# A change to a kernel

A Trainium2 kernel in raw Bass. Each change is traced through the code before it is run; then its result is given, and at the end why.

## The inputs

From the reference program:

~~~python
kernel_name = 'mk_decoder_preln_d2_seqx_r4_e1f229'
~~~

The reference program's inputs, by name, type and shape:

~~~text
x: float32 [8, 512, 256]
ctx_1024: float32 [8, 64, 256]
mask_Bx1xSxS2_bk1: bool [8, 1, 512, 64]
L0_attn_w_q: float32 [256, 1024]
L0_attn_w_k: float32 [256, 1024]
L0_attn_w_v: float32 [256, 1024]
L0_attn_w_proj: float32 [1024, 256]
L0_attn_b_proj: float32 [256]
L0_attn_ln_gamma: float32 [256]
L0_attn_ln_beta: float32 [256]
L0_xattn_Wq: float32 [256, 256]
L0_xattn_bq: float32 [256]
L0_xattn_Wk: float32 [256, 256]
L0_xattn_bk: float32 [256]
L0_xattn_Wv: float32 [256, 256]
L0_xattn_bv: float32 [256]
L0_ffn_W1: float32 [8, 1024, 256]
L0_ffn_b1: float32 [8, 1024]
L0_ffn_W2: float32 [8, 256, 1024]
L0_ffn_b2: float32 [8, 256]
L1_attn_gate_norm_w: float32 [256]
L1_attn_gate_in_norm_w: float32 [256]
L1_attn_gate_w: float32 [8, 256]
L1_attn_gp_norm_w: float32 [8, 256]
L1_attn_gp_w: float32 [8, 1024, 256]
L1_attn_dp_norm_w: float32 [8, 512]
L1_attn_dp_w: float32 [8, 256, 512]
L1_xattn_Wq: float32 [256, 256]
L1_xattn_bq: float32 [256]
L1_xattn_Wk: float32 [256, 256]
L1_xattn_bk: float32 [256]
L1_xattn_Wv: float32 [256, 256]
L1_xattn_bv: float32 [256]
L1_xattn_Wo: float32 [256, 256]
L1_xattn_bo: float32 [256]
L1_ffn_w1: float32 [1024, 256]
L1_ffn_b1: float32 [1024]
L1_ffn_w2: float32 [256, 1024]
L1_ffn_b2: float32 [256]
~~~

## The kernel

This version passes the check below. Parts that the changes do not touch are left out, as marked.

~~~python
from contextlib import ExitStack
import numpy as np
import concourse.bass as bass
from concourse import mybir
F32 = mybir.dt.float32
F16 = mybir.dt.float16
BF16 = mybir.dt.bfloat16
I32 = mybir.dt.int32
U32 = mybir.dt.uint32
U8 = mybir.dt.uint8
ALU = mybir.AluOpType
ACT = mybir.ActivationFunctionType
# ... lines 13 to 17 left out
B, S, D = 8, 512, 256
# ... lines 19 to 141 left out
def self_attention(core, x, w_q, w_k, w_v, w_proj, b_proj, gamma, beta):
# ... lines 143 to 152 left out
    with ExitStack() as ctx:
# ... lines 154 to 212 left out
        VALUES = {1: (1, 0), 3: (1, 1), 5: (1, 2), 7: (1, 3), 12: (0, 0), 13: (0, 1), 14: (0, 2), 15: (0, 3)}
# ... lines 214 to 216 left out
        in_order = []
        for h in range(H):
            in_order.append(("qk", h))
            if h == TURN_ROWS:
                in_order += [("rows", c) for c in range(DC)]
            in_order.append(("proj", h) if h % 2 == 0 else ("turn", h))
            if h in VALUES:
                in_order.append(("v", VALUES[h]))
        bank_of = {job: n % 2 for n, job in enumerate(in_order)}
        st_bank = lambda n: ST + (1 if n == H * KT - 1 else n % 3)
        st_free = {H * KT - 1: 2, 1: 2}
        with nc.Block() as block:
# ... lines 229 to 267 left out
            def _(pe):
# ... lines 269 to 308 left out
                def rows(c, pair):
                    s = c % 2
                    if pair == 0:
# ... lines 312 to 315 left out
                    for j in (2 * pair, 2 * pair + 1):
# ... lines 317 to 411 left out
                for pair, (half, t) in enumerate(FIRST_V):
                    rows(0, pair)
# ... lines 414 to 525 left out
            def _(dve):
# ... lines 527 to 555 left out
                def row_max(c, pair):
                    dve.wait_ge(row_full, 1)
                    dve.sem_inc(row_full, -1)
                    nc.vector.tensor_reduce(top[:, c % 2, 2 * pair:2 * pair + 2], ps[:, ROW:ROW + 2, :], AX.X,
                                            ALU.max).then_inc(row_taken, 1)
                    if pair % 2:
# ... lines 562 to 707 left out
                for pair, (half, t) in enumerate(FIRST_V):
                    row_max(0, pair)
# ... lines 710 to 815 left out
        self.core, self.bank = core, bank
# ... lines 817 to 841 left out
    def turn_chunk(self, c, bank=None):
        nc, ps, bank = self.core.nc, self.core.ps, self.bank if bank is None else bank
# ... lines 844 to 850 left out
    def chunk_out(self, act, c, bank=None):
# ... lines 852 to 855 left out
class GateRows:
    E, K = 8, 2
    SEQUENCES = (3, B - 3)
# ... lines 859 to 864 left out
        E, K, T = self.E, self.K, self.ROOM_T
# ... lines 866 to 872 left out
        self.probs, self.hot, self.before = (sb(n, [P, T, E]) for n in ("probs", "hot", "before"))
# ... lines 874 to 955 left out
    def slots(self, dve, h, bank, bank_free=None):
        nc, ps, E, n = self.core.nc, self.core.ps, self.E, self.TILES[h]
        N = n * E
        place, before, hot, sums = (x[:, 0:n] for x in (self.place, self.before, self.hot, self.sums))
        dve.wait_ge(self.counts_full, 1)
        dve.sem_inc(self.counts_full, -1)
        upto_count = ps[:, bank, 0:N].rearrange("p (t e) -> p t e", e=E)
        tile_count = ps[:, bank, N:2 * N].rearrange("p (t e) -> p t e", e=E)
        for e in range(E):
            nc.vector.tensor_tensor_scan(before[:, :, e], self.ones_col[:, 0:n], tile_count[:, :, e], 0.0, ALU.mult, ALU.add)
        dve.drain()
        nc.vector.tensor_tensor(self.carry[:, h + 1, :], self.carry[:, h, :], before[:, n - 1, :], ALU.add)
        dve.drain()
        nc.vector.tensor_tensor(before, before, tile_count, ALU.subtract)
        dve.drain()
        last = nc.vector.tensor_tensor(place, before, upto_count, ALU.add)
        if bank_free is not None:
            last.then_inc(bank_free, 1)
        dve.drain()
        nc.vector.tensor_tensor(place, place, self.each(self.carry[:, h, :], n), ALU.add)
        dve.drain()
        nc.vector.tensor_scalar(hot, place, float(self.ROOM), None, ALU.is_le)
        nc.vector.tensor_scalar(place, place, -1.0, None, ALU.add)
        dve.drain()
        nc.vector.tensor_tensor(place, place, self.each(self.base[:], n), ALU.add)
        dve.drain()
        nc.vector.tensor_tensor(place, place, hot, ALU.mult)
        dve.drain()
        for i in range(self.K):
            nc.vector.tensor_tensor(self.kept[i][:, 0:n], self.kept[i][:, 0:n], place, ALU.mult)
            dve.drain()
            nc.vector.tensor_reduce(sums, self.kept[i][:, 0:n], AX.X, ALU.add)
            dve.drain()
            nc.vector.tensor_scalar(self.slot[:, i, self.tiles(h)], sums, float(self.ROWS), None, ALU.add)
            dve.drain()
        dve.drain().then_inc(self.slots_made, 1)
# ... lines 992 to 1000 left out
def middle(core, gate, context, w_q, b_q, w_k, b_k, w_v, b_v, w_1, b_1, w_2, b_2, gate_norm, gate_in_norm, gate_w):
# ... lines 1002 to 1006 left out
    BANKS, EARLY = 8, 6
    E = gate.E
    VALUES, ROOTS, QUANTISE, GATES = 1, 2, 3, 4
    GATE_STEPS = GATES
    EARLY_PARTS = len(gate.SEQUENCES) - 1
    CHOICE = [sum(gate.SEQUENCES[:h + 1]) - 1 + GATES for h in range(EARLY_PARTS)]
    ps16 = lambda i: ps[:, i, :].bitcast(BF16)
    with ExitStack() as ctx:
# ... lines 1015 to 1051 left out
        g_v, g_a = sbg("v", [P, TT, D]), sbg("a", [P, 2, TT, D])
        g_r, g_rT = sbg("r", [P, TT, D], BF16), sbg("rT", [P, TT, DC, P], BF16)
        g_junk = sbg("junk", [P, TT * D], BF16)
        ones = sbg("ones", [P, P])
        gw, gw_below = sbg("gw", [E, D]), sbg("gw_below", [E, D])
        gw_sum, gw_mean = sbg("gw_sum", [P, 1]), sbg("gw_mean", [P, 1])
        half_up, half_down = sbg("half_up", [P, 1]), sbg("half_down", [P, 1])
        gwT = sbg("gwT", [P, DC, E], BF16)
        up, minus_up = sbg("up", [P, 1]), sbg("minus_up", [P, 1])
        semg = lambda name: core.sem(f"gate_{name}", ctx)
        gate_loaded = core.sem("gate_loaded")
        gw_part, gw_total, gw_round, gw_turned = (semg(n) for n in ("gw_part", "gw_total", "gw_round", "gw_turned"))
        v_ready, squared, per_made, u_made, zeros_made = (semg(n) for n in ("v_ready", "squared", "per_made", "u_made", "zeros_made"))
        r_made, r_turned, r_out, gates_full = (semg(n) for n in ("r_made", "r_turned", "r_out", "gates_full"))
        a_used = semg("a_used")
        loaded, b_loaded = lasting("loaded"), lasting("b_loaded")
        w_loaded, w_used, b1_used = [sem("w_loaded0"), sem("w_loaded1")], sem("w_used"), sem("b1_used")
        over = AcrossMax(core, ctx, "c_over", 3, 6, 7)
        free = [sem(f"free{i}") for i in range(BANKS)]
        w_round, v_made = sem("w_round"), sem("v_made")
        pre_full, pre_out, v_full, cols_full, cols_out = (
            sem(n) for n in ("pre_full", "pre_out", "v_full", "cols_full", "cols_out"))
        normed, rows_made, rows_turned, rows_out = (sem(n) for n in ("normed", "rows_made", "rows_turned", "rows_out"))
        sc_full, less_top, exp_pe, exp_dve = (sem(n) for n in ("sc_full", "less_top", "exp_pe", "exp_dve"))
        pT_full, pT_out, av_full = sem("pT_full"), sem("pT_out"), sem("av_full")
        f_normed, f_made, f_turned, f_out = (sem(n) for n in ("f_normed", "f_made", "f_turned", "f_out"))
        w2T_full, w2T_out, b1_set = sem("w2T_full"), sem("w2T_out"), sem("b1_set")
        pair_full, pair_out, wT_full, wT_out = (sem(n) for n in ("pair_full", "pair_out", "wT_full", "wT_out"))
        outT_full, outT_out, back_full = sem("outT_full"), sem("outT_out"), sem("back_full")
        early = ["c0", "c1", "cols", "gw", "wq", "k0", "k1"] + [f"v{i}" for i in range(B // 2)] + ["wk0", "wk1", "bk", "gwT"]
        early += ["rows00", "rows01", "scores0", "rows10", "rows11"]
        early_bank = {job: n % EARLY for n, job in enumerate(early)}
        in_order = []
        for b in range(B + GATE_STEPS):
            if b < B:
                in_order += [("pT", b), ("w2T", b, 0), ("w2T", b, 1)]
            if 1 <= b <= B:
                in_order += [("f_rows", b - 1, 0), ("f_rows", b - 1, 1)]
            if b + 1 < B:
                in_order += [("scores", b + 1)]
            if b < B:
                in_order += [("w2T", b, 2), ("w2T", b, 3), ("av", b, 0), ("av", b, 1)]
            if 0 <= b - GATES < B:
# ... lines 1095 to 1104 stand in the diff
                in_order += [("pair", b, 1)]
            if b + 2 < B:
                in_order += [("rows", b + 2, 0), ("rows", b + 2, 1)]
            if b < B:
                in_order += [("wT", b)]
            if 0 <= b - QUANTISE < B:
                in_order += [("gate_rows", b - QUANTISE)]
        bank_of = {job: n % BANKS for n, job in enumerate(in_order)}
        with nc.Block() as block:
            @block.sync
            def _(sp):
                sp.dma_start(c_rows[:], context.rearrange("b s d -> (b s) d").rearrange("(t p) d -> p t d", p=P)).then_inc(loaded, 16)
                for i, src in enumerate((w_q, w_k, w_v)):
                    sp.dma_start(w[:, i], src.rearrange("(c p) n -> p c n", p=P)).then_inc(loaded, 16)
                for dst, src in ((bq_col, b_q), (bk_col, b_k)):
                    for c in range(DC):
                        sp.dma_start(dst[:, c:c + 1], src[c * P:(c + 1) * P].unsqueeze(1)).then_inc(loaded, 16)
                sp.dma_start(bv_row[:], row_of(b_v)).then_inc(loaded, 16)
                sp.dma_start(gw[:], gate_w).then_inc(gate_loaded, 16)
                sp.dma_start(norm1[:], row_of(gate_norm)).then_inc(gate_loaded, 16)
                sp.dma_start(norm2[:], row_of(gate_in_norm)).then_inc(gate_loaded, 16)
                sp.dma_start(b1_rows[:], b_1.rearrange("g (c p) -> (g c) p", p=P)).then_inc(b_loaded, 16)
                sp.dma_start(b2_rows[:], b_2.rearrange("g (c p) -> (g c) p", p=P)).then_inc(b_loaded, 16)
                for g in range(B):
                    if g >= 2:
                        sp.wait_ge(w_used, 1)
                        sp.sem_inc(w_used, -1)
                    sp.dma_start(w2[:, g % 2], w_2[g].rearrange("(c p) o -> p c o", p=P)).then_inc(w_loaded[g % 2], 16)
                    sp.dma_start(w1[:, g % 2, :, 0:D], w_1[g].rearrange("(c p) h -> p c h", p=P)).then_inc(w_loaded[g % 2], 16)
                    if g == 1:
                        zeros = outT[:].rearrange("p c s -> p (c s)")
                        sp.wait_ge(zeros_made, 1)
                        sp.sem_inc(zeros_made, -1)
                        for e in range(E):
                            sp.dma_start(gate.inbox[e * gate.ROOM:(e + 1) * gate.ROOM, :].rearrange("(p t) d -> p (t d)", p=P),
                                         zeros).then_inc(gate.zeroed, 16)
                        sp.dma_start(gate.outbox[gate.ROWS:gate.ROWS + 1, :], zeros[0:1, 0:D]).then_inc(gate.zeroed, 16)
                sp.wait_ge(w_used, 2)
                sp.sem_inc(w_used, -2)
                sp.wait_ge(loaded, 16 * 9)
                sp.wait_ge(b_loaded, 16 * 2)
                sp.wait_ge(gate_loaded, 16 * 3)
            @block.gpsimd
# ... lines 1148 to 1165 left out
            def _(pe):
                def take(bank):
                    pe.wait_ge(free[bank], 1)
                    pe.sem_inc(free[bank], -1)
# ... lines 1170 to 1228 left out
                def pair(g, m):
                    bank = bank_of["pair", g, m]
                    if m == 0:
                        pe.wait_ge(w2T_out, 4)
                        pe.sem_inc(w2T_out, -4)
                        pe.wait_ge(b1_set, 1)
                        pe.sem_inc(b1_set, -1)
                    take(bank)
                    for c in range(FC):
                        last = nc.tensor.matmul(ps[:, bank, 0:D + 1], w2T[:, c, m * P:(m + 1) * P], w1[:, g % 2, c, :],
                                                start=(c == 0), stop=(c == FC - 1))
                    last.then_inc(pair_full, 1)
# ... lines 1241 to 1294 left out
                for bank in range(BANKS):
                    pe.sem_inc(free[bank], 1)
# ... lines 1297 to 1340 left out
                for m in range(DC):
                    take(early_bank[f"wk{m}"])
                    for c in range(DC):
                        last = nc.tensor.matmul(ps[:, early_bank[f"wk{m}"], :], wqT[:, c, m * P:(m + 1) * P], kT[:, c, :],
                                                start=(c == 0), stop=(c == DC - 1))
                    last.then_inc(pre_full, 1)
                take(early_bank["bk"])
                for c in range(DC):
                    last = nc.tensor.matmul(ps[0:1, early_bank["bk"], :], bq_col[:, c:c + 1], kT[:, c, :],
                                            start=(c == 0), stop=(c == DC - 1))
                last.then_inc(pre_full, 1)
                pe.wait_ge(gw_round, 1)
                pe.sem_inc(gw_round, -1)
                take(early_bank["gwT"])
                for c in range(DC):
                    last = nc.tensor.transpose(ps[:, early_bank["gwT"], c * E:(c + 1) * E], gw[:, c * P:(c + 1) * P], ident[0:E, 0:E])
                last.then_inc(gw_turned, 1)
                for c in range(DC):
                    rows(0, c, early_bank[f"rows0{c}"])
                pe.wait_ge(pre_out, DC + 1)
                pe.sem_inc(pre_out, -(DC + 1))
                scores(0, early_bank["scores0"])
                for c in range(DC):
                    rows(1, c, early_bank[f"rows1{c}"])
                pe.wait_ge(v_made, 1)
                pe.sem_inc(v_made, -1)
                for b in range(B + GATE_STEPS):
                    if b < B:
                        turn_weights(b)
                        turn_w2(b, 0)
                        turn_w2(b, 1)
                    if 1 <= b <= B:
                        for c in range(DC):
                            f_rows(b - 1, c)
                    if b + 1 < B:
                        scores(b + 1, bank_of["scores", b + 1])
                    if b < B:
                        turn_w2(b, 2)
                        turn_w2(b, 3)
                        values(b, 0)
                        values(b, 1)
                    if 0 <= b - GATES < B:
                        gates(b - GATES)
# ... lines 1384 to 1397 stand in the diff
                    if b < B:
                        pair(b, 1)
                    if b + 2 < B:
                        for c in range(DC):
                            rows(b + 2, c, bank_of["rows", b + 2, c])
                    if b < B:
                        turn_pair(b)
                    if 0 <= b - QUANTISE < B:
                        gate_rows(b - QUANTISE)
                for bank in range(BANKS):
                    take(bank)
            @block.scalar
            def _(act):
                def early_out(dst, src, job, column=None):
                    act.wait_ge(pre_full, 1)
                    act.sem_inc(pre_full, -1)
                    if column is None:
                        nc.scalar.activation(dst, src, ACT.Copy).then_inc(free[early_bank[job]], 1)
                    else:
                        nc.scalar.activation(dst, src, ACT.Identity, bias=column).then_inc(free[early_bank[job]], 1)
                    act.drain().then_inc(pre_out, 1)
                def normalise(b):
                    for t in range(TT):
                        n = b * TT + t
                        nc.scalar.activation(xn[:, t, :], X[:, n, :], ACT.Identity, scale=ln.rstd[:, n:n + 1], bias=shift[:, n:n + 1])
                    act.drain().then_inc(rows_made, 1)
                def f_normalise(b):
                    act.wait_ge(f_normed, 1)
                    act.sem_inc(f_normed, -1)
                    for t in range(TT):
                        nc.scalar.activation(f_xn[:, t, :], X[:, b * TT + t, :], ACT.Identity, scale=f_ln.rstd[:, t:t + 1],
                                             bias=f_shift[:, t:t + 1])
                    act.drain().then_inc(f_made, 1)
                def rows_turned_out(c, bank):
                    act.wait_ge(rows_turned, 1)
                    act.sem_inc(rows_turned, -1)
                    nc.scalar.activation(xnT[:, c, :], ps[:, bank, :], ACT.Copy).then_inc(free[bank], 1)
                    act.drain().then_inc(rows_out, 1)
                def f_rows_out(b, c):
                    bank = bank_of["f_rows", b, c]
                    act.wait_ge(f_turned, 1)
                    act.sem_inc(f_turned, -1)
                    nc.scalar.activation(f_xnT[:, c, :], ps[:, bank, :], ACT.Copy).then_inc(free[bank], 1)
# ... lines 1441 to 1449 left out
                def weights_out(b):
# ... lines 1451 to 1453 left out
                    nc.scalar.activation(probsT[:], ps[0:SK, bank, :], ACT.Copy).then_inc(free[bank], 1)
                    act.drain().then_inc(pT_out, 1)
                def w2_out(g, i):
# ... lines 1457 to 1459 left out
                    nc.scalar.activation(w2T[:, 2 * i:2 * i + 2, :].rearrange("p c h -> p (c h)"), ps[:, bank, :],
                                         ACT.Copy).then_inc(free[bank], 1)
                    act.drain().then_inc(w2T_out, 1)
                def pair_turned(g, m):
                    bank = bank_of["pair", g, m]
# ... lines 1465 to 1467 left out
                    nc.scalar.activation(bias[:, g % 2, m:m + 1], ps[:, bank, D:D + 1], ACT.Identity,
                                         bias=b2_col[:, g * DC + m:g * DC + m + 1]).then_inc(free[bank], 1)
# ... lines 1470 to 1473 left out
                def wT_turned(g):
# ... lines 1475 to 1477 left out
                    nc.scalar.activation(wT[:].rearrange("p c h -> p (c h)"), ps[:, bank, :], ACT.Copy).then_inc(free[bank], 1)
                    act.drain().then_inc(wT_out, 1)
                def outputs_out(b, m):
# ... lines 1481 to 1483 left out
                    nc.scalar.activation(outT[:, m, :], ps[:, bank, :], ACT.Identity, bias=bias[:, b % 2, m:m + 1]).then_inc(free[bank], 1)
                    act.drain().then_inc(outT_out, 1)
                def experts_rows(b):
                    for t in range(TT):
                        n = b * TT + t
                        nc.scalar.activation(gate.u[:, n, :], X[:, n, :], ACT.Identity, scale=u_factor[:, b % 2, t:t + 1],
                                             bias=u_shift[:, b % 2, t:t + 1])
                    act.drain().then_inc(u_made, 1)
# ... lines 1492 to 1500 left out
                    a = g_a[:, b % 2]
                    for t in range(TT):
                        nc.scalar.activation(a[:, t, :], a[:, t, :], ACT.Identity, scale=per[:, b % 2, t:t + 1], bias=up[:])
                    act.drain()
                    nc.scalar.activation(g_r[:].rearrange("p t d -> p (t d)"), a.rearrange("p t d -> p (t d)"), ACT.Identity,
                                         bias=minus_up[:])
                    act.drain().then_inc(r_made, 1)
                    act.drain().then_inc(a_used, 1)
                def gate_rows_out(b):
                    bank = bank_of["gate_rows", b]
                    act.wait_ge(r_turned, 1)
                    act.sem_inc(r_turned, -1)
                    nc.scalar.activation(g_rT[:].rearrange("p t c q -> p (t c q)"), ps16(bank), ACT.Copy).then_inc(free[bank], 1)
                    act.drain().then_inc(r_out, 1)
                act.wait_ge(loaded, 16 * 9)
                for c in range(DC):
                    early_out(cT[:, c, :], ps[:, early_bank[f"c{c}"], :], f"c{c}")
                act.wait_ge(cols_full, 1)
                act.sem_inc(cols_full, -1)
                cols = early_bank["cols"]
                nc.scalar.activation(b1_col[:], ps[:, cols, 0:B * FC], ACT.Copy)
                nc.scalar.activation(b2_col[:], ps[:, cols, B * FC:B * (FC + DC)], ACT.Copy).then_inc(free[cols], 1)
                act.drain().then_inc(cols_out, 1)
                early_out(wqT[:].rearrange("p c n -> p (c n)"), ps[:, early_bank["wq"], :], "wq")
                for m in range(DC):
                    early_out(kT[:, m, :], ps[:, early_bank[f"k{m}"], :], f"k{m}", bk_col[:, m:m + 1])
                for m in range(DC):
                    early_out(wk_all[:, m, :], ps[:, early_bank[f"wk{m}"], :], f"wk{m}")
                early_out(bk_row[:], ps[0:1, early_bank["bk"], :], "bk")
                act.wait_ge(normed, 1)
                act.sem_inc(normed, -1)
                normalise(0)
                for c in range(DC):
                    rows_turned_out(c, early_bank[f"rows0{c}"])
                normalise(1)
                powers(0)
                for c in range(DC):
                    rows_turned_out(c, early_bank[f"rows1{c}"])
                normalise(2)
                for b in range(B + GATE_STEPS):
                    if b < B:
                        weights_out(b)
                        w2_out(b, 0)
                        w2_out(b, 1)
# ... lines 1545 to 1550 stand in the diff
                    if b + 1 < B:
                        powers(b + 1)
                    if b == B:
                        square(b - ROOTS)
                    if b == 1:
                        act.wait_ge(gate.zeroed, 16 * (E + 1))
# ... lines 1557 to 1562 stand in the diff
                        square(b - ROOTS)
                    if 0 <= b - QUANTISE < B:
                        quantise(b - QUANTISE)
                    if 0 <= b - ROOTS and b < B:
                        square(b - ROOTS)
                    if b < B:
                        pair_turned(b, 1)
# ... lines 1570 to 1577 stand in the diff
                    if 0 <= b - QUANTISE < B:
# ... lines 1579 to 1585 stand in the diff
            @block.vector
            def _(dve):
                def statistics(b):
                    for n in range(b * TT, (b + 1) * TT):
                        nc.vector.bn_stats(ln.stats[:, n, :], X[:, n, :])
                def less_maximum(bank):
                    dve.wait_ge(sc_full, 1)
                    dve.sem_inc(sc_full, -1)
                    rows = ps[:, bank, 0:TT * SK].rearrange("p (t k) -> p t k", k=SK)
                    nc.vector.tensor_reduce(top[:], rows, AX.X, ALU.max)
                    dve.drain()
                    nc.vector.tensor_tensor(probs[:], rows, top[:].unsqueeze(2).broadcast_to([P, TT, SK]),
                                            ALU.subtract).then_inc(free[bank], 1)
                    dve.drain().then_inc(less_top, 1)
                def seed(value, half, tmp, root):
                    nc.vector.tensor_scalar(tmp.bitcast(I32), value.bitcast(I32), 1, None, ALU.arith_shift_right)
                    nc.vector.tensor_scalar(half, value, -0.5, None, ALU.mult)
                    dve.drain()
                    nc.vector.tensor_scalar(root.bitcast(I32), tmp.bitcast(I32), -1.0, RSQRT_SEED, ALU.mult, ALU.add)
                    dve.drain()
                def newton(root, half, tmp):
                    for _ in range(3):
                        nc.vector.tensor_tensor(tmp, root, root, ALU.mult)
                        dve.drain()
                        nc.vector.tensor_tensor(tmp, tmp, half, ALU.mult)
                        dve.drain()
                        nc.vector.scalar_tensor_tensor(out=root, in0=tmp, scalar=1.5, in1=root, op0=ALU.add, op1=ALU.mult)
                        dve.drain()
                def gate_values(b):
                    dve.drain()
                    for n in range(b * TT, (b + 1) * TT):
                        nc.vector.bn_aggr(mean_var[:, n, :], core.row_stats[:, n, :])
                    dve.drain()
                    for t in range(TT):
                        n = b * TT + t
                        nc.vector.scalar_tensor_tensor(out=g_v[:, t, :], in0=X[:, n, :], scalar=mean_var[:, n, 0:1], in1=norm1[:],
                                                       op0=ALU.subtract, op1=ALU.mult)
                    dve.drain().then_inc(v_ready, 1)
                    if b >= 2:
                        dve.wait_ge(a_used, 1)
                        dve.sem_inc(a_used, -1)
                    nc.vector.tensor_tensor(g_a[:, b % 2], g_v[:], norm2[:].unsqueeze(1).broadcast_to([P, TT, D]), ALU.mult)
                    dve.drain()
                    nc.vector.tensor_reduce(g_peak[:, b % 2, :], g_a[:, b % 2], AX.X, ALU.max, apply_absolute_value=True)
# ... lines 1630 to 1669 left out
                def gate_logits(b):
# ... lines 1671 to 1673 left out
                    nc.vector.scalar_tensor_tensor(out=gate.logits[:, seq, :], in0=ps[:, bank, 0:TT * E].rearrange("p (t e) -> p t e", e=E),
                                                   scalar=gw_mean[:], in1=g_step[:, seq].unsqueeze(2).broadcast_to([P, TT, E]),
                                                   op0=ALU.mult, op1=ALU.mult).then_inc(free[bank], 1)
                def add_values(b):
# ... lines 1678 to 1681 left out
                    for i in range(2):
# ... lines 1683 to 1690 left out
                        last.then_inc(free[bank], 1)
# ... lines 1692 to 1698 left out
                def add_outputs(b):
                    for i in range(2):
# ... lines 1701 to 1704 left out
                        nc.vector.tensor_tensor(seq, ps[:, bank, :].rearrange("p (j d) -> p j d", d=D), seq,
                                                ALU.add).then_inc(free[bank], 1)
# ... lines 1707 to 1730 left out
                    nc.vector.tensor_scalar(w[:, i], w[:, i], per_step[:, i:i + 1], ROUND, ALU.mult, ALU.add)
                dve.drain()
                for i in range(3):
                    nc.vector.tensor_scalar(w[:, i], w[:, i], -ROUND, step[:, i:i + 1], ALU.add, ALU.mult)
                dve.drain().then_inc(w_round, 1)
                dve.wait_ge(gw_total, 1)
                dve.sem_inc(gw_total, -1)
                nc.vector.tensor_scalar(gw_mean[:], ps[:, early_bank["gw"], 0:1], 1.0 / (E * D), 1e-5, ALU.mult, ALU.max).then_inc(free[early_bank["gw"]], 1)
                dve.drain()
                nc.vector.tensor_scalar(half_up[:], gw_mean[:], 0.5, None, ALU.mult)
                nc.vector.tensor_scalar(half_down[:], gw_mean[:], -0.5, None, ALU.mult)
                dve.drain()
                nc.vector.tensor_scalar(gw_below[:], gw[:], half_down[0:E, :], None, ALU.is_lt)
                dve.drain()
                nc.vector.scalar_tensor_tensor(out=gw[:], in0=gw[:], scalar=half_up[0:E, :], in1=gw_below[:],
                                               op0=ALU.is_gt, op1=ALU.subtract).then_inc(gw_round, 1)
                for b in range(4, B):
                    statistics(b)
                dve.drain()
                for n in range(NT):
                    nc.vector.bn_aggr(ln.mean_var[:, n, :], ln.stats[:, n, :])
                dve.drain()
                ln.inverse_root(dve)
                nc.vector.scalar_tensor_tensor(out=shift[:], in0=ln.mean_var[:, :, 0], scalar=-1.0, in1=ln.rstd[:],
                                               op0=ALU.mult, op1=ALU.mult)
                dve.drain().then_inc(normed, 1)
                for i in range(B // 2):
                    bank = early_bank[f"v{i}"]
                    dve.wait_ge(v_full, 1)
                    dve.sem_inc(v_full, -1)
                    nc.vector.tensor_tensor(v[:, 2 * i:2 * i + 2, :], ps[0:SK, bank, :].rearrange("p (j d) -> p j d", d=D),
                                            bv_row[0:SK, :].unsqueeze(1).broadcast_to([SK, 2, D]), ALU.add).then_inc(free[bank], 1)
                dve.drain().then_inc(v_made, 1)
                dve.wait_ge(gw_turned, 1)
                dve.sem_inc(gw_turned, -1)
                nc.vector.tensor_copy(gwT[:].rearrange("p c e -> p (c e)"), ps[:, early_bank["gwT"], 0:DC * E]).then_inc(free[early_bank["gwT"]], 1)
                gate.numbers(dve)
                less_maximum(early_bank["scores0"])
                for b in range(B + GATE_STEPS):
                    if b + 1 < B:
                        less_maximum(bank_of["scores", b + 1])
                    if b < B:
                        add_values(b)
# ... lines 1774 to 1779 stand in the diff
                        add_outputs(b - 1)
                    if 0 <= b - GATES < B:
                        gate_logits(b - GATES)
                    if b in CHOICE:
                        gate.less_maximum(dve, CHOICE.index(b))
                    if 0 <= b - ROOTS and b < B:
# ... lines 1786 to 1794 stand in the diff
    def __init__(self, core, ctx):
        self.core = core
        self.K = 2
        self.ROWS = NT * P
        self.outbox = core.nc.dram_tensor("expert_out", (self.ROWS + 1, D), F32, kind="Internal").ap()
        self.slot = core.sb("m_slot", [P, self.K, NT + 2 * TT], U32, ctx)
        self.share = core.sb("m_share", [P, self.K, NT + 2 * TT], F32, ctx)
    def prepare(self, ctx):
        self.got = self.core.sb("b_got", [P, self.K, TT, D], F32, ctx)
        self.slot_now = self.core.sb("b_slot_now", [P, self.K, TT], U32, ctx)
        self.fetched = [[self.core.sem(f"b_fetched{i}{t}") for t in range(TT)] for i in range(self.K)]
        self.used = self.core.sem("b_used", ctx)
    def choose(self, pool, b, first=False):
        if not first:
            pool.wait_ge(self.used, self.K * TT)
            pool.sem_inc(self.used, -(self.K * TT))
        self.core.nc.gpsimd.tensor_copy(self.slot_now[:], self.slot[:, :, bass.ds(b * TT, TT)])
        pool.drain()
    def fetch(self, pool, choices):
        for i in choices:
            for t in range(TT):
                self.core.nc.gpsimd.indirect_dma_start(
                    out=self.got[:, i, t, :], out_offset=None, in_=self.outbox,
                    in_offset=bass.IndirectOffsetOnAxis(ap=self.slot_now[:, i, t:t + 1], axis=0),
                    bounds_check=self.ROWS, oob_is_err=False).then_inc(self.fetched[i][t], 16)
    def add(self, dve, b, choices=range(2)):
        for i in choices:
            for t in range(TT):
                row = self.core.X[:, b * TT + t, :]
                dve.wait_ge(self.fetched[i][t], b * 16 + 16)
                self.core.nc.vector.scalar_tensor_tensor(
                    out=row, in0=self.got[:, i, t, :], scalar=self.share[:, i, bass.ds(b * TT + t, 1)], in1=row,
                    op0=ALU.mult, op1=ALU.add).then_inc(self.used, 1)
            dve.drain()
    def leave(self, dve):
        for t in range(TT):
            for i in range(self.K):
                dve.wait_ge(self.fetched[i][t], 16 * (B + 2))
def experts(core, routes, gate, up_norm, up_w, down_norm, down_w):
    nc, X, ps, ident, ident16 = core.nc, core.X, core.ps, core.ident, core.ident16
    E, I, K = 8, 512, 2
    ROOM = min(int(I * 1.5), NT * P // E)
    ROWS = E * ROOM
    assert ROOM == gate.ROOM
# ... lines 1839 to 1844 left out
    with ExitStack() as outer:
# ... lines 1846 to 1854 left out
        with ExitStack() as ctx:
# ... lines 1856 to 1859 left out
            BUFFERS = 3
            W_UP, W_ALL = OC * D, OC * D + DC * I
            stage = [sb(f"stage{j}", [P, W_ALL]) for j in range(BUFFERS)]
# ... lines 1863 to 1865 left out
            w_sum, half_w, minus_half_w = sb("w_sum", [P, BUFFERS, 2]), sb("half_w", [P, 2]), sb("minus_half_w", [P, 2])
            ones = sb("ones", [P, P])
            w_loaded, w_used = [sem(f"w_loaded{j}") for j in range(BUFFERS)], sem("w_used")
            w_part, w_total, w_round, w_turned, w_out, w3_used = (
                sem(n) for n in ("w_part", "w_total", "w_round", "w_turned", "w_out", "w3_used"))
            REST, COUNTS, TURNED = len(gate.SEQUENCES) - 1, 7, 4
            with nc.Block() as block:
                @block.sync
                def _(sp):
                    for e in range(E):
                        j = e % BUFFERS
                        if e >= BUFFERS:
                            sp.wait_ge(w_used, 1)
                            sp.sem_inc(w_used, -1)
                        sp.dma_start(up[j], up_w[e].rearrange("(c p) h -> p c h", p=P)).then_inc(w_loaded[j], 16)
                        sp.dma_start(down[j], down_w[e].rearrange("(c p) i -> p c i", p=P)).then_inc(w_loaded[j], 16)
                    sp.dma_start(up_n[:], row_of(up_norm)).then_inc(up_loaded, 16)
                    sp.wait_ge(gate.sent, 16 * K * NT)
                    for e in range(2):
                        load(sp, e, e)
                    sp.wait_ge(w_used, BUFFERS)
                    sp.sem_inc(w_used, -BUFFERS)
                @block.gpsimd
                def _(pool):
                    for part in range(1, REST + 1):
                        gate.send(pool, part)
                    pool.wait_ge(gate.sent, 16 * K * NT)
                @block.scalar
                def _(act):
                    gate.power(act, REST)
                    def magnitudes(e):
                        j = e % BUFFERS
                        act.wait_ge(w_loaded[j], 32)
                        act.sem_inc(w_loaded[j], -32)
                        for i, w in enumerate((up[j], down[j])):
                            flat = w.rearrange("p c n -> p (c n)")
                            nc.scalar.activation(junk[:, 0:flat.shape[1]], flat, ACT.Abs, accum_out=w_sum[:, j, i:i + 1])
                            act.drain()
                        act.drain().then_inc(w_part, 1)
                    def turned_out(e):
                        for i in range(3):
                            act.wait_ge(w_turned, 1)
                            act.sem_inc(w_turned, -1)
                            dst = upT[:, e, i, :] if i < DC else downT[:, e].rearrange("p c n -> p (c n)")
                            nc.scalar.activation(dst, ps16(TURNED + i), ACT.Copy).then_inc(w_out, 1)
                    for e in range(BUFFERS):
# ... lines 1912 to 1919 stand in the diff
                        pe.wait_ge(w_part, 1)
                        pe.sem_inc(w_part, -1)
                        nc.tensor.matmul(ps[:, e % BUFFERS, 0:2], ones[:], w_sum[:, e % BUFFERS, :], start=True, stop=True).then_inc(w_total, 1)
                    def turn(e):
                        pe.wait_ge(w_round, 1)
                        pe.sem_inc(w_round, -1)
                        if e:
                            pe.wait_ge(w_out, 3)
                            pe.sem_inc(w_out, -3)
                        for m in range(DC):
                            for c in range(OC):
                                last = nc.tensor.transpose(ps16(TURNED + m)[:, c * P:(c + 1) * P],
                                                           w3[:, c * D + m * P:c * D + (m + 1) * P], ident16[:])
                            last.then_inc(w_turned, 1)
                        for c in range(IC):
                            for m in range(DC):
                                at = OC * D + m * I + c * P
                                last = nc.tensor.transpose(ps16(TURNED + DC)[:, c * D + m * P:c * D + (m + 1) * P], w3[:, at:at + P], ident16[:])
                        last.then_inc(w_turned, 1)
                        pe.drain().then_inc(w3_used, 1)
                    pe.wait_ge(gate.kept_made, 1)
                    pe.sem_inc(gate.kept_made, -1)
                    gate.count(pe, REST, COUNTS)
                    for e in range(BUFFERS):
                        total(e)
                    for e in range(E):
                        turn(e)
                        if e + BUFFERS < E:
                            total(e + BUFFERS)
                    pe.wait_ge(w_out, 3)
                    pe.sem_inc(w_out, -3)
                @block.vector
                def _(dve):
                    nc.vector.memset(ones[:], 1.0)
                    gate.less_maximum(dve, REST)
                    gate.choose(dve, REST)
                    gate.slots(dve, REST, COUNTS)
                    for e in range(E):
                        j = e % BUFFERS
                        dve.wait_ge(w_total, 1)
                        dve.sem_inc(w_total, -1)
                        mean = w_mean[:, e, :]
                        for i, n in enumerate((O * D, D * I)):
                            nc.vector.tensor_scalar(mean[:, i:i + 1], ps[:, j, i:i + 1], 1.0 / n, 1e-5, ALU.mult, ALU.max)
                        dve.drain()
                        nc.vector.tensor_scalar(half_w[:], mean, 0.5, None, ALU.mult)
                        nc.vector.tensor_scalar(minus_half_w[:], mean, -0.5, None, ALU.mult)
                        dve.drain()
                        parts = ((0, up[j], slice(0, W_UP)), (1, down[j], slice(W_UP, W_ALL)))
                        flat = lambda w: w.rearrange("p c n -> p (c n)")
                        for i, w, part in parts:
                            nc.vector.tensor_scalar(below[:, part], flat(w), minus_half_w[:, i:i + 1], None, ALU.is_lt)
                        dve.drain()
                        if e:
                            dve.wait_ge(w3_used, 1)
                            dve.sem_inc(w3_used, -1)
                        for i, w, part in parts:
                            nc.vector.scalar_tensor_tensor(out=w3[:, part], in0=flat(w), scalar=half_w[:, i:i + 1], in1=below[:, part],
                                                           op0=ALU.is_gt, op1=ALU.subtract)
                        dve.drain().then_inc(w_round, 1)
                        dve.drain().then_inc(w_used, 1)
                    dve.wait_ge(w3_used, 1)
                    dve.sem_inc(w3_used, -1)
        with ExitStack() as ctx:
            sb = lambda name, shape, dt=F32: core.sb(f"e_{name}", shape, dt, ctx)
            sem = lambda name: core.sem(f"e_{name}", ctx)
            lasting = lambda name: core.sem(f"e_{name}")
            down_n = sb("down_n", [P, E, I])
            junk = sb("junk", [P, 2 * I], BF16)
            value, half, tmp, rstd, peak, per_step = (sb(n, [P, RT]) for n in ("value", "half", "tmp", "rstd", "peak", "per_step"))
            h_peak = sb("h_peak", [P, RT])
            h_squares, step, h_step = sb("h_squares", [P, RT]), sb("step", [P, 2, RT]), sb("h_step", [P, 2, RT])
            minus_round = sb("minus_round", [P, 1])
            per_row = sb("per_row", [P, 2, RT])
            a, r, rT = sb("a", [P, 2, RT, D]), sb("r", [P, RT, D], BF16), sb("rT", [P, RT, DC, P], BF16)
# ... lines 1995 to 2007 left out
            with nc.Block() as block:
# ... lines 2009 to 2053 left out
                def _(act):
# ... lines 2055 to 2115 left out
                    with act.Fori(0, E // 2 - 2) as pair:
# ... lines 2117 to 2188 left out
                def _(dve):
# ... lines 2190 to 2252 left out
                    with dve.Fori(0, E // 2 - 1) as pair:
                        for j in range(2):
                            expert(pair * 2 + j, j, last=False)
# ... lines 2256 to 3085 left out
~~~

## The check

Each version is built for the chip and then run in the instruction-level simulator with its race detector on. The run must end, and the outputs must be finite and agree with the reference within bounds. A version can fail by a data race, a semaphore race, a deadlock, NaN or inf, wrong values, a read of memory that it has not written, or a refusal by the build. The simulator fills memory that was never written with NaN and refuses most reads of bytes that still belong to an earlier tile.

## Change 1, to the kernel above

~~~diff
--- before.py
+++ after.py
@@ -1095,10 +1095,10 @@
                 in_order += [("gates", b - GATES)]
             if 1 <= b <= B:
                 in_order += [("outT", b - 1, 0), ("outT", b - 1, 1)]
+            if b < B:
+                in_order += [("pair", b, 0)]
             if b - 1 in CHOICE:
                 in_order += [("counts", CHOICE.index(b - 1))]
-            if b < B:
-                in_order += [("pair", b, 0)]
             if 1 <= b <= B:
                 in_order += [("back", b - 1, 0), ("back", b - 1, 1)]
             if b < B:
@@ -1384,14 +1384,14 @@
                     if 1 <= b <= B:
                         for m in range(DC):
                             outputs(b - 1, m)
+                    if b < B:
+                        pair(b, 0)
                     if b - 1 in CHOICE:
                         part = CHOICE.index(b - 1)
                         pe.wait_ge(gate.kept_made, 1)
                         pe.sem_inc(gate.kept_made, -1)
                         take(bank_of["counts", part])
                         gate.count(pe, part, bank_of["counts", part])
-                    if b < B:
-                        pair(b, 0)
                     if 1 <= b <= B:
                         turn_back(b - 1, 0)
                         turn_back(b - 1, 1)
@@ -1545,6 +1545,8 @@
                     if 1 <= b <= B:
                         for c in range(DC):
                             f_rows_out(b - 1, c)
+                    if b == B:
+                        experts_rows(B - 1 - QUANTISE)
                     if b < B:
                         w2_out(b, 2)
                         w2_out(b, 3)
@@ -1557,6 +1559,8 @@
                     if 1 <= b <= B:
                         for m in range(DC):
                             outputs_out(b - 1, m)
+                    if b == B - 1:
+                        f_normalise(b)
                     if b < B:
                         pair_turned(b, 0)
                     if b > B and b - ROOTS < B:
@@ -1570,8 +1574,9 @@
                     if b + 2 < B:
                         for c in range(DC):
                             rows_turned_out(c, bank_of["rows", b + 2, c])
+                    if b < B - 1:
+                        f_normalise(b)
                     if b < B:
-                        f_normalise(b)
                         wT_turned(b)
                     if b + 3 < B:
                         normalise(b + 3)
@@ -1579,7 +1584,7 @@
                         gate_rows_out(b - QUANTISE)
                     if b in CHOICE[1:]:
                         gate.power(act, CHOICE.index(b))
-                    if 0 <= b - QUANTISE < B:
+                    if 0 <= b - QUANTISE < B and b != B - 1:
                         experts_rows(b - QUANTISE)
                     if b == CHOICE[0]:
                         gate.power(act, 0)
@@ -1774,6 +1779,8 @@
                         f_statistics(b)
                     if b - 1 in CHOICE:
                         gate.choose(dve, CHOICE.index(b - 1))
+                        bank = bank_of["counts", CHOICE.index(b - 1)]
+                        gate.slots(dve, CHOICE.index(b - 1), bank, free[bank])
                     if b >= B and b - ROOTS < B:
                         gate_roots(b - ROOTS)
                     if 1 <= b <= B:
@@ -1786,9 +1793,6 @@
                         gate_roots(b - ROOTS)
                     if 0 <= b - VALUES < B:
                         gate_values(b - VALUES)
-                    if b - 1 in CHOICE:
-                        bank = bank_of["counts", CHOICE.index(b - 1)]
-                        gate.slots(dve, CHOICE.index(b - 1), bank, free[bank])
                 dve.wait_ge(a_used, 2)
                 dve.sem_inc(a_used, -2)
 class Routes:
@@ -1912,8 +1916,8 @@
                         magnitudes(e)
                     for e in range(E):
                         turned_out(e)
-                        if e + BUFFERS < E:
-                            magnitudes(e + BUFFERS)
+                        if 1 <= e and e - 1 + BUFFERS < E:
+                            magnitudes(e - 1 + BUFFERS)
                 @block.tensor
                 def _(pe):
                     def total(e):
~~~

### Trace

1. Hunks in order.
 - `in_order`: `("pair", b, 0)` moves ahead of `("counts", ...)`, so two banks at one step swap.
 - PE loop: `pair(b, 0)` moves ahead of the count block (`gate.kept_made`, `take`, `gate.count`).
 - ACT: `experts_rows(4)` leaves the end of b=7 for b=8, after `f_rows_out` (`gate.u`, `u_factor`, `u_made`).
 - ACT: `f_normalise(7)` moves before `pair_turned(7, 0)` (`f_xn`, `f_normed`, `f_made`).
 - DVE: `gate.slots` moves to just after `gate.choose` (`counts_full`, `free[bank]`, `slots_made`).
 - Experts block, ACT: `magnitudes(e + BUFFERS)` becomes `magnitudes(e - 1 + BUFFERS)`, only for `1 <= e` (`w_loaded`, `w_sum`, `w_part`).

2. Constants. B=8, `SEQUENCES` is (3, 5), GATES=4, so `EARLY_PARTS` is 1 and `CHOICE` is [6]. The count block runs only at b=7. Jobs at b=7 number pT 0, w2T 1-2, f_rows 3-4, w2T 5-6, av 7-8, gates 9, outT 10-11, pair(7,0) 12, counts 13, back 14-15, pair(7,1) 16, wT 17, gate_rows 18. With 8 banks, pair(7,0) reuses the bank of f_rows(6,1), freed by ACT in `f_rows_out`; counts reuses that of w2T(7,2), freed by `w2_out`. Both frees precede ACT's new `f_normalise(7)`. Both `in_order` and the PE calls moved together, so job and bank still agree.

3. Can DVE now block forever in `slots`, which waits for `counts_full`? PE reaches the count after `pair(7, 0)`, which needs `w2T_out` 4 (ACT, earlier in b=7), `b1_set`, and its bank. `kept_made` is expected from `choose`, already issued; its body is left out. The `b1_set` writer is left out too. Could it wait on `slots_made`? In the old order `slots` followed `gate_roots(5)`, which needs ACT's `square(5)`, issued after `pair_turned(7, 0)`, which needs `pair(7, 0)`; such a link would already have been a cycle there. `wT` at position 17 needs `gate_logits(3)` from DVE, but PE meets that after the count. No cycle is visible here.

4. Does `f_normalise(7)` overwrite `f_xn` while PE still transposes sequence 6? ACT has consumed both `f_turned` increments in `f_rows_out(6, c)` by then, so those reads are done. Its `f_normed` comes from `f_statistics(7)`, ahead of `choose` on DVE, following `av(7)`, which PE issues before `outputs(6)`. That move holds.

5. Is `u_factor[:, 0]` of sequence 4 overwritten before the late `experts_rows(4)`? Its next user is sequence 6. `gate_roots(6)` runs at DVE b=8 and its body is left out; the roots consume `square(6)`, which ACT issues under `if b == B`, after `experts_rows(4)`. The condition `b != B - 1` drops only sequence 4 from the end, so the order of `u_made` stays 3, 4, 5. Nothing printed breaks.

6. Experts block, ACT against PE. ACT first runs `magnitudes(e)` for e=0, 1, 2: three `w_part` increments. PE runs `total(0)`, `total(1)`, `total(2)`, each with `pe.wait_ge(w_part, 1)` and `pe.sem_inc(w_part, -1)`, leaving 0. Next on PE:
 - `turn(0)`: three `w_turned` increments, two from the `m` loop and one after the `c` loop.
 - `if e + BUFFERS < E: total(e + BUFFERS)`, so `total(3)`, which waits for a fourth `w_part`.
 - only afterwards `turn(1)`.

7. ACT after the first three magnitudes: `turned_out(0)` takes all three `w_turned`. Then e=0 fails `1 <= e`, so no magnitudes follow. Next is `turned_out(1)`, whose first line is `act.wait_ge(w_turned, 1)`. The value is 0, and the next increments belong to `turn(1)`. `magnitudes(3)` stands behind that call.

8. Does another writer of `w_part` or `w_turned` exist? The printed block increments `w_part` only in `magnitudes` and `w_turned` only in `turn`. DVE stays ahead: `w_total` of 0, 1 and 2 lets it make w3 for e=0 and, after `w3_used`, for e=1, but it increments neither semaphore. So PE waits at `total(3)` for `magnitudes(3)`, ACT waits in `turned_out(1)` for `turn(1)`, and `turn(1)` is queued behind `total(3)`. The old line issued `magnitudes(3)` right after `turned_out(0)`, which met `total(3)`.

9. Later trips need no tracing, since the stall comes at the first. The pages describe each engine as its own instruction stream synchronised by semaphores, so neither queue can pass its wait.

10. Weighing: the moves in `middle` show no fault in printed lines. The experts hunk moves ACT's magnitudes one turn later while PE keeps its total one turn earlier, giving a certain two-engine cycle on every schedule. The forecast is a deadlock at `total(3)` against `turned_out(1)`.

Verdict before the run: it deadlocks (chance of passing: 2 in 100).

### Result

The version deadlocked.

~~~text
DeadlockException: Deadlock detected!
simulate(): machine quiescent with 5 timeline(s) still parked — deadlock:
  Core 0: ACT waits for PE, PE waits for ACT.
  The program has branches, so an instruction said to be still to come may never run.
  Core 0: ACT is stuck at I-25914 (EventSemaphore, just before kernel.py:1914): g_w_turned (Sem242) is 0 and must be >= 1. PE I-26067 (Matmult, kernel.py:1935) would add 1, but comes 11 instructions after I-26054, where PE is stuck; 20 more instructions would add to it.
  Core 0: PE is stuck at I-26054 (EventSemaphore, just before kernel.py:1926): g_w_part (Sem239) is 0 and must be >= 1. ACT I-25928 (Drain, just before kernel.py:1914) would add 1, but comes 11 instructions after I-25914, where ACT is stuck; 4 more instructions would add to it.
  Core 0: PL is stuck at I-26534 (EventSemaphore, just after kernel.py:998): barrier_Pool_Activation_PE_DVE_SP_gather (Sem96) is 0 and must be >= 4. ACT I-26525 (Drain, just after kernel.py:1914) would add 1, but comes 73 instructions after I-25914, where ACT is stuck; 15 more instructions would add to it.
  Core 0: SP is stuck at I-25736 (EventSemaphore, just before kernel.py:1884): g_w_used (Sem238) is 0 and must be >= 1. DVE I-26432 (Drain, just before kernel.py:1967) would add 1, but comes 4 instructions after I-26428, where DVE is stuck; 5 more instructions would add to it.
  ... the rest is left out
~~~

## Trying a fix

Steps 6 to 8 found this fault: ACT's wait at 0 is g_w_turned (Sem242) in `turned_out(1)`; PE's is g_w_part (Sem239) in `total(3)`. PE's total must move one turn later too; this keeps the change's later `magnitudes`, while restoring ACT's lines would undo it.

~~~diff
--- before.py
+++ after.py
@@ -1949,6 +1949,6 @@
                     for e in range(E):
                         turn(e)
-                        if e + BUFFERS < E:
-                            total(e + BUFFERS)
+                        if 1 <= e and e - 1 + BUFFERS < E:
+                            total(e - 1 + BUFFERS)
                     pe.wait_ge(w_out, 3)
                     pe.sem_inc(w_out, -3)
~~~

`turn(1)` now precedes `total(3)`, so ACT can finish `turned_out(1)` and issue `magnitudes(3)`. The trips e=1 to 5 supply totals 3 to 7 on both engines. DVE already has totals 0 to 2, enough for `w_round` of turns 1 and 2, and `total(e + 2)` always precedes `turn(e + 2)`. Reuse of `ps` and `w_sum` stays behind earlier waits. The remaining risk is a race in the moves inside `middle` or in later code, which seems small. Chance of passing: 92 in 100.

The patched version passed the check.

The patched version passed the check but was not run on a chip. The pass confirms that the place of `total(3)` ahead of `turn(1)`, with `magnitudes(3)` behind `turned_out(1)`, was the fault; it proves none of the moves in `middle` singly. The patch cures the cycle and keeps the later `magnitudes`. It gives up one turn of lead: `total(3)` now follows `turn(1)` instead of `turn(0)`. Restoring the old condition on ACT instead should also mend it (not run), but takes back that hunk.

## Why change 1 failed

Two in-order engines that feed each other need compatible orders, not identical ones: a wait may not stand ahead of the work that lets the other engine reach its increment. The old code kept this by pairing `magnitudes(e + BUFFERS)` with `total(e + BUFFERS)` after the same turn. The Trainium skill's architecture overview gives each engine its own instruction stream, synchronised through semaphores. By that, a chip would hang too (not run).

The trace in hindsight. Steps 6 to 8 decided it, and they hold.

Step 3 left open the bodies of `choose` and the `b1_set` writer, and step 5 the body of `gate_roots`; both rested on left-out lines. The patched version passed with those moves in `middle` unchanged, so the check finds no fault in them taken together.

To carry over. When one engine's prefetch in a software-pipelined loop is moved later, follow the trips of every engine that consumes it, from the first one the move touches. Check that no wait for the prefetch stands ahead of work that the prefetching engine needs in order to reach it; a wait that stands later than that is safe from this cycle.
